# A change to a kernel

A Trainium2 kernel in raw Bass. Each change is traced through the code before it is run; then its result is given, and at the end why.

## The inputs

From the reference program:

~~~python
kernel_name = 'mk_conv_attn_hybrid_d2_conv_nchw768_r4_b6fe8a'
~~~

The reference program's inputs, by name, type and shape:

~~~text
x: float32 [4, 192, 16, 16]
L0_conv_w1: float32 [2, 8, 24, 24]
L0_conv_b1: float32 [2, 8, 24]
L0_conv_w2: float32 [2, 8, 24, 24]
L0_conv_b2: float32 [2, 8, 24]
L1_attn_w_qkv: float32 [192, 576]
L1_attn_b_qkv: float32 [576]
L1_attn_w_proj: float32 [192, 192]
L1_attn_b_proj: float32 [192]
L1_ffn_w_gate: float32 [192, 16]
L1_ffn_expert_bias: float32 [16]
L1_ffn_wg: float32 [16, 192, 384]
L1_ffn_wu: float32 [16, 192, 384]
L1_ffn_wd: float32 [16, 384, 192]
L1_ffn_swg: float32 [192, 384]
L1_ffn_swu: float32 [192, 384]
L1_ffn_swd: float32 [384, 192]
~~~

## The kernel

This version passes the check below. Parts that the changes do not touch are left out, as marked.

~~~python
from contextlib import ExitStack
import numpy as np
import concourse.bass as bass
from concourse import mybir
F32 = mybir.dt.float32
BF16 = mybir.dt.bfloat16
F16 = mybir.dt.float16
F32R = mybir.dt.float32r
I32 = mybir.dt.int32
U32 = mybir.dt.uint32
ALU = mybir.AluOpType
ACT = mybir.ActivationFunctionType
AX = mybir.AxisListType
B, C, H, W = 4, 192, 16, 16
N = H * W
TOK = B * N
# ... lines 17 to 27 left out
HEADS, HD = 12, 16
QUAD = 4
QUADS = HEADS // QUAD
# ... lines 31 to 33 left out
SCALE = HD ** -0.5
# ... lines 35 to 47 left out
MAIN = 37856
LATE = 3
BEFORE = 3
SPECTRAL = 2 * 2 * 768 + 3 * N + 4 * C + 3 * B * C + GROUPS * 2 * GC + 2 * GROUPS * B * MODES + B * (2 * C + IM - GC) + GROUPS * 129 + 4 * MODES
# ... lines 52 to 72 left out
def constants():
# ... lines 74 to 77 left out
    forward = np.concatenate([np.cos(angle), -np.sin(angle)], 1) / np.sqrt(N)
    twice = np.where((k2.ravel() == 0) | (k2.ravel() == W // 2), 1.0, 2.0)[:, None]
    real, imag = twice * np.cos(angle).T / np.sqrt(N), -twice * np.sin(angle).T / np.sqrt(N)
    order = np.arange(N).reshape(N // 4, 4).T.ravel()
    inverse = np.zeros((128, 3, N))
# ... lines 83 to 94 left out
    before = (p[:, None] < p[None, :]) * 1.0
# ... lines 96 to 100 left out
F_IDENT = F_INV + 3 * N
# ... lines 102 to 106 left out
def program(nc, a, out):
    ctx = ExitStack()
    with ctx:
        def sb(name, shape, dt=F32):
            return ctx.enter_context(nc.sbuf_tensor(name, shape, dt))
        def sem(name):
            return ctx.enter_context(nc.semaphore(name))
# ... lines 114 to 123 left out
        before, ones, upto = cb[:, 0:128], cb[:, 128:256], cb[0:E, 256:256 + E]
# ... lines 125 to 130 left out
        v_bias = sb("v_bias", [128, QUADS])[:, :]
        tok = sb("tok", [128, NT, C])
        tok_b = sb("tok_b", [128, NT, C])
        main = sb("main", [128, MAIN])
        at = [0]
        def carve(cols, start=None):
            at[0] = (at[0] if start is None else start) + cols
            assert at[0] <= MAIN, at[0]
            return main[:, at[0] - cols:at[0]]
        img = carve(2 * 768, E * GU - SPECTRAL).rearrange("p (q f) -> p q f", q=2)
        x_res = carve(2 * 768).rearrange("p (q f) -> p q f", q=2)
        inv = carve(3 * N).rearrange("p (k n) -> p k n", k=3)
# ... lines 143 to 146 left out
        assert at[0] <= (E - LATE) * GU
# ... lines 148 to 153 left out
        assert at[0] == E * GU
        wgate = sb("wgate", [128, 3, E])
        carve(0, E * GU + 4 * (GU + DN) + 4 * TILE - 40 * N)
        assert at[0] >= (E - LATE) * GU
        qk_sb = carve(2 * QUADS * 2 * N).rearrange("p (s m n) -> p s m n", s=2 * QUADS, m=2)
        q_shifted = carve(QUADS * N).rearrange("p (s n) -> p s n", s=QUADS)
        negmax = carve(QUADS * 2 * 128).rearrange("p (s q f) -> p s q f", s=QUADS, q=2)
        v_sb = carve(2 * 2 * HEADS * 32).rearrange("p (s k h d) -> p s k h d", s=2, k=2, h=HEADS)
        probs_flat = carve(2 * 8 * N)
        x_base = at[0]
        assert x_base == E * GU + 4 * (GU + DN) + 4 * TILE
        xT = carve(B * 2 * N).rearrange("p (b k n) -> p b k n", b=B, k=2)
# ... lines 166 to 169 left out
        after_xT = at[0]
        probs = probs_flat.rearrange("p (s h k n) -> p s h k n", s=2, h=QUAD, k=2)
        o_sb = carve(2 * 3 * N).rearrange("p (s j n) -> p s j n", s=2, j=3)
        after_o = at[0]
        by_query = carve(N)
        recip = carve(N // 32)
        v_bias_rows = o_sb[:, 0].rearrange("p j n -> p (j n)")[:, 0:QUADS * 128].rearrange("p (j n) -> p j n", j=QUADS)
        den = carve(N)
        stats = carve(NT * 6).rearrange("p (t s) -> p t s", t=NT)
        meanvar = carve(NT * 2).rearrange("p (t s) -> p t s", t=NT)
        std = carve(NT)
        rstd = carve(NT)
        eps_col = sb("eps_col", [128, 1])[:, :]
        warm = sb("warm", [128, 1])[:, :]
        warm_silu = sb("warm_silu", [128, 1])[:, :]
        ended_act = sb("ended_act", [128, 1])[:, :]
# ... lines 186 to 197 stand in the diff
        assert at[0] <= after_o
        is_part = carve(NT * TOPK * 64, after_o).bitcast(F16).rearrange("p (s q) -> p s q", s=NT * TOPK)
        assert at[0] <= xhat_start
        dense = carve(2 * 2 * N, after_xhat).rearrange("p (s m n) -> p s m n", s=2, m=2)
        silu_s = [carve(512, after_xhat), carve(512)]
        weight = carve(NT * TOPK).rearrange("p (t k) -> p t k", t=NT)
        slot_token = carve(32).bitcast(I32)
        slot_pair = carve(32).bitcast(U32)
        expert_i = carve(64).bitcast(I32)
        used_i = carve(2).bitcast(I32)
        tile_used = carve(32)
# ... lines 209 to 216 left out
        temporary = at[0]
# ... lines 218 to 231 left out
        assert at[0] <= MAIN - 4 * C
        xg = carve(2 * C, x_base + B * 2 * N).rearrange("p (s c) -> p s c", s=2)
# ... lines 234 to 236 left out
        assert at[0] <= after_xT
# ... lines 238 to 241 left out
        assert at[0] <= x_base
        y_back = carve(NT * TOPK * C, 0).rearrange("p (t k c) -> p t k c", t=NT, k=TOPK)
        out_T = carve(B * 2 * N).rearrange("p (b k n) -> p b k n", b=B, k=2)
        def read_back(queue, t):
            queue.dma_start(y_back[:, t].rearrange("p k c -> p (k c)"),
                            pair_rows[TOPK * TILE * t:TOPK * TILE * (t + 1), :].rearrange("(p k) c -> p (k c)", k=TOPK)).then_inc(back[t], 16)
        gu_e = lambda e: main[:, bass.ds(e * GU, GU)]
        dn_e = lambda e: down_all[:, bass.ds(e * DN, DN)]
        grid = ctx.enter_context(nc.psum_tensor("grid", [128, QUAD, 512], F32))
        bank = [grid[:, i, :] for i in range(QUAD)] + [ctx.enter_context(nc.psum_tensor(f"bank{i}", [128, 512], F32)) for i in range(QUAD, 8)]
        names = """ld_fwd ld_const ld_w1 ld_w2 ld_res ld_attn ld_qkv ld_shared ld_gu ld_dn
        zeroed w_zeroed w_spread filled eps_set negated
        spec_done spec_act spec_dve hid_done hid_ready y_done y_clipped y_ready img_done img_ready
        tok_done tok_ready tok_b_ready stats_ready mv_ready std_ready rstd_ready xhat_ready
        xT_done xT_ready v_bias_ready v_bias_done out_bias_ready first_done first_ready odd_rows_set dense_done dense_ready v_done v_ready smax_done smax_ready rT_done shift_ready
        st_done exp_ready pv_done by_query_ready recip_ready den_ready norm_ready proj_done attn_ready
        stats2 mv2 refined std2 rstd2 xhat2_ready xhat2_last xhat2_stored x2T_done x2T_ready
        logits_done gap_ready other_ready route member_ready tables_ready rank_done count_done base_done end_done inv_done
        padded_ready ended_ready is_part_ready id_tile_ready experts_done expert_ready used_ready loop_act loop_dve pair_ready slot_pair_ready scattered slot_token_ready
        sg_done su_done silu_s_ready hid_s_ready shared_done shared_ready
        xg_done xgT_ready w_gu_ready w_gu_first w_dn_ready gate_up_done silu_ready hidden_ready hT_done hT_ready down_done y_out_ready
        mixed half_mixed outT_done outT_ready stored""".split()
        S = {n: sem(n) for n in names}
        ld_pix = [sem(f"ld_pix{b}") for b in range(B)]
# ... lines 266 to 271 stand in the diff
            with engine.Fori(1, SURE // 2) as i:
                step(2 * i, 0, i)
                step(2 * i + 1, 1, i)
            step(SURE, 0, SURE // 2)
            used = engine.value_load(used_i[0:1, 0:1], min_val=SURE, max_val=TILES)
            with engine.Fori(SURE // 2, PAIRS - 1) as i:
                with engine.If(used > 2 * i + 1):
                    step(2 * i + 1, 1, i)
                    step(2 * i + 2, 0, i + 1)
            with engine.If(used > TILES - 2):
                for t in range(TILES - 2, TILES):
                    step(t, t % 2, t // 2)
# ... lines 284 to 294 left out
        def out_bank(b):
            return bank[6 if b == B - 1 else 7]
        def max_bank(n, h):
            return bank[h if n == 0 else RING[(2 * n + h - 2) % 3]]
        def score_banks(n):
            i = 2 if n == SPAN - 2 else 0
            return slice(i, i + 2)
        def dense_quads(p):
            return [m for m in (2 * p + 1, 2 * p + 2) if m < B * QUADS]
        def dense_bank(p, form):
            if p == 0:
                return bank[(5, 6)[form]][:, 0:N]
            return bank[6][:, N:2 * N] if form else bank[7][:, 0:N]
# ... lines 308 to 311 left out
        def dense_copies(p):
            quads = dense_quads(p)
            slot = quads[0] % (2 * QUADS)
            together = [slice(0, 2)] if len(quads) == 2 and slot + 1 < 2 * QUADS else [slice(f, f + 1) for f in range(len(quads))]
            return [(forms, part) for forms in together for part in range(2)]
        def value_bank(b, h):
            if b == 0:
                return bank[RING[h]][:, 0:C]
            return bank[6][:, N:N + C] if h else bank[7][:, 0:C]
# ... lines 321 to 328 left out
        def load_blocks(queue, dst, src, sem):
            for k in range(2):
                i, o = slice(BLK * k, BLK * k + BLK), slice(BLK * k, BLK * k + BLK)
                im = slice(IM + BLK * k, IM + BLK * k + BLK)
                block_k = src.rearrange("r (q k) i o -> k r i q o", k=2)[k]
                for r in range(2):
                    queue.dma_start(dst[i, :, r, o], block_k[r]).then_inc(sem, 16)
                    queue.dma_start(dst[im, :, 1 - r, o], block_k[r]).then_inc(sem, 16)
        @block.sync
        def _(sp):
# ... lines 339 to 346 left out
            sp.dma_start(cb[:, :], a["tables_bf16"]).then_inc(S["ld_attn"], 16)
            sp.dma_start(x_res, a["x"].rearrange("b c h w -> (b c h w)")
                         .rearrange("(q p f) -> p q f", q=2, p=128)).then_inc(S["ld_res"], 16)
            for rows, m, start in ((slice(0, 128), 0, 0), (slice(0, 128), 1, C - 128), (slice(64, 128), 2, 128), (slice(0, 64), 2, 0)):
                for part in range(2):
                    sp.dma_start(w_d[rows, m, :, part, :], a["w_qkv"][start:start + rows.stop - rows.start, part * C:(part + 1) * C]
                                 .rearrange("p (j n) -> p j n", j=QUADS)).then_inc(S["ld_qkv"], 16)
            sp.dma_start(w_v[:, 0, :], a["w_qkv"][0:128, 2 * C:3 * C]).then_inc(S["ld_qkv"], 16)
            sp.dma_start(w_v[:, 1, :], a["w_qkv"][C - 128:C, 2 * C:3 * C]).then_inc(S["ld_qkv"], 16)
            sp.dma_start(w_v[64:128, 2, :], a["w_qkv"][128:C, 2 * C:3 * C]).then_inc(S["ld_qkv"], 16)
            sp.dma_start(w_v[0:64, 2, :], a["w_qkv"][0:C - 128, 2 * C:3 * C]).then_inc(S["ld_qkv"], 16)
            sp.wait_ge(S["w_zeroed"], 6)
            with nc.allow_non_contiguous_dma(reason="a bias per row"):
                for part in range(2):
# ... lines 361 to 372 stand in the diff
            sp.dma_start(wgate[:, 2, :], a["expert_bias"].partition_broadcast(128)).then_inc(S["ld_attn"], 16)
            sp.dma_start(shared_gu[:, 0:FF], a["swg"][0:128, :]).then_inc(S["ld_shared"], 16)
            sp.dma_start(shared_gu[:, FF:2 * FF], a["swu"][C - 128:C, :]).then_inc(S["ld_shared"], 16)
            sp.dma_start(shared_gu[64:128, 2 * FF:], a["swg"][128:C, :]).then_inc(S["ld_shared"], 16)
            sp.dma_start(shared_gu[0:64, 2 * FF:], a["swu"][0:C - 128, :]).then_inc(S["ld_shared"], 16)
            sp.dma_start(shared_dn[:, :].rearrange("p (k c) -> p k c", k=FC),
                         a["swd"].rearrange("(k p) c -> p k c", k=FC)).then_inc(S["ld_shared"], 16)
            gu_all = main[:, 0:E * GU].rearrange("p (e g) -> p e g", g=GU)
            def load_gate_up(start, end):
                for cols, rows, src, source_rows in ((slice(0, FF), slice(0, 128), "wg", slice(0, 128)),
                                                     (slice(FF, 2 * FF), slice(0, 128), "wu", slice(C - 128, C)),
                                                     (slice(2 * FF, GU), slice(64, 128), "wg", slice(128, C)),
                                                     (slice(2 * FF, GU), slice(0, 64), "wu", slice(0, C - 128))):
                    sp.dma_start(gu_all[rows, start:end, cols],
                                 a[src][start:end, source_rows, :].rearrange("e p f -> p e f")).then_inc(S["ld_gu"], 16)
            def load_down(start, end):
                sp.dma_start(down_all[:, start * DN:end * DN].rearrange("p (x c) -> p x c", c=C),
                             a["wd"][start:end].rearrange("e f c -> (e f) c").rearrange("(x p) c -> p x c", p=128)).then_inc(S["ld_dn"], 16)
            def spread_rows(p):
                if p == 0:
                    sp.wait_ge(S["odd_rows_set"], 2)
                for forms, part in dense_copies(p):
                    last = dense_quads(p)[forms.stop - 1]
                    slot = last % (2 * QUADS) + 1
                    sp.wait_ge(S["dense_ready"], 2 * p + forms.stop)
                    if last >= 2 * QUADS:
# ... lines 399 to 404 stand in the diff
            sp.wait_ge(S["tok_ready"], B)
            load_down(*DN_GROUPS[1])
# ... lines 407 to 420 stand in the diff
            for t in range(0, NT, 2):
                read_back(sp, t)
            for b in range(B):
                sp.wait_ge(S["outT_ready"], b + 1)
                sp.dma_start(out[b].rearrange("(k p) h w -> p k (h w)", k=2), out_T[0:CH, b]).then_inc(S["stored"], 16)
            sp.wait_ge(S["stored"], 16 * B)
        @block.gpsimd
        def _(pool):
            nc.gpsimd.memset(w1, 0.0).then_inc(S["zeroed"], 1)
            nc.gpsimd.memset(b1, 0.0).then_inc(S["zeroed"], 1)
            nc.gpsimd.memset(w2, 0.0).then_inc(S["zeroed"], 1)
            nc.gpsimd.memset(pix[:, :, 2 * C:], 0.0).then_inc(S["zeroed"], 1)
            pool.wait_ge(S["zeroed"], 4)
            nc.gpsimd.memset(b1[32:IM, :], 1.0).then_inc(S["zeroed"], 1)
            pool.wait_ge(S["zeroed"], 5)
            nc.gpsimd.memset(first_bias[:, 0:1], 0.0).then_inc(S["w_zeroed"], 1)
            nc.gpsimd.memset(first_bias[:, 1:2], 1.0).then_inc(S["w_zeroed"], 1)
            nc.gpsimd.memset(v_bias, 0.0).then_inc(S["w_zeroed"], 1)
            nc.gpsimd.memset(wgate[:, 1, :], 0.0).then_inc(S["w_zeroed"], 1)
            nc.gpsimd.memset(wproj, 0.0).then_inc(S["w_zeroed"], 1)
            nc.gpsimd.memset(w_first, 0.0).then_inc(S["w_zeroed"], 1)
            nc.gpsimd.memset(negmax, 0.0).then_inc(S["filled"], 1)
            nc.gpsimd.memset(v_sb, 1.0).then_inc(S["filled"], 1)
            pool.wait_ge(S["hid_ready"], 2 * GROUPS)
            for part in range(2):
# ... lines 446 to 452 stand in the diff
            nc.gpsimd.tensor_scalar(iota_h, iota, -1.0, None, ALU.mult).then_inc(S["tables_ready"], 1)
            nc.gpsimd.tensor_scalar(first_slot_h, iota[:, 0:32], float(TILE), None, ALU.mult).then_inc(S["tables_ready"], 1)
            nc.gpsimd.tensor_copy(pair_id_h, pair_id).then_inc(S["tables_ready"], 1)
            def store_rows(t):
                pool.dma_start(xhat_rows[128 * t:128 * t + 128, :], xhat2[:, t, :]).then_inc(S["xhat2_stored"], 16)
            refined = [0]
            def refine(instruction):
                refined[0] += 1
                instruction.then_inc(S["refined"], 1)
                pool.wait_ge(S["refined"], refined[0])
            for b in range(B - 1):
                tiles = slice(2 * b, 2 * b + 2)
# ... lines 465 to 523 left out
        def _(act):
# ... lines 525 to 531 left out
            for b in range(B):
                act.wait_ge(S["spec_done"], 2 * b + 1)
                act.activation(spec[:, 0:2, b * MODES:(b + 1) * MODES],
                               bank[2 * b][:, 0:2 * MODES].rearrange("p (q m) -> p q m", q=2), ACT.Copy).then_inc(S["spec_act"], 1)
# ... lines 536 to 541 left out
            act.wait_ge(S["eps_set"], 1)
            act.activation(warm, eps_col, ACT.Sqrt)
            def token_major(s):
                pair, h = s // 2, s % 2
                act.wait_ge(S["tok_done"], s + 1)
                dst = tok[:, 4 * pair + h:4 * pair + h + 3:2, :].rearrange("p b (g i) -> p b g i", i=3)
                src = bank[s][:, 0:3 * 128].rearrange("p (i b g) -> p b g i", i=3, b=2)
                act.activation(dst, src, ACT.Copy).then_inc(S["tok_ready"], 1)
            def deviations(tiles, mv, std_sem):
                act.wait_ge(S[mv], tiles.stop)
                act.activation(std[:, tiles.start:tiles.stop], meanvar[:, tiles.start:tiles.stop, 1], ACT.Sqrt, bias=eps_col).then_inc(S[std_sem], 1)
            def xT_rows(b):
# ... lines 554 to 560 stand in the diff
            def dense_rows(p):
                act.wait_ge(S["dense_done"], p + 1)
                if p >= 2:
                    wait_spread(act, dense_quads(p - 2)[0])
                for form, m in enumerate(dense_quads(p)):
                    j = m % QUADS
                    act.activation(dense[:, p % 2, form, :], dense_bank(p, form), ACT.Identity, bias=dense_bias[:, j:j + 1]).then_inc(S["dense_ready"], 1)
            def values(b):
                if b == 0:
                    act.wait_ge(S["filled"], FILL_SET)
                act.wait_ge(S["v_done"], b + 1)
# ... lines 572 to 578 stand in the diff
            def shared_silu(u):
                act.wait_ge(S["sg_done"], u + 1)
                if u >= 2:
                    act.wait_ge(S["hid_s_ready"], u - 1)
                act.activation(silu_s[u % 2], bank[shared_banks(u)[0]][:, :], ACT.Silu).then_inc(S["silu_s_ready"], 1)
            for s in range(2):
                token_major(s)
            deviations(HALVES[0], "mv_ready", "std_ready")
            for b in range(2):
                xT_rows(b)
            for s in range(2, 4):
                token_major(s)
# ... lines 591 to 597 left out
            for n in range(SPAN):
                b, u, quad = n // UNITS, n % UNITS, n // 2
                act.wait_ge(S["st_done"], n + 1)
                if quad >= 2:
                    act.wait_ge(S["pv_done"], quad - 1)
                act.activation(probs[:, quad % 2, 2 * (n % 2):2 * (n % 2) + 2, :, :].rearrange("p h k n -> p h (k n)"), grid[:, score_banks(n), :], ACT.Exp, scale=SCALE).then_inc(S["exp_ready"], 1)
# ... lines 604 to 619 left out
            def columns(t, p):
# ... lines 621 to 623 left out
                act.activation(xgT[:, p], bank[5][:, 0:256].rearrange("p (k n) -> p k n", k=2), ACT.Copy).then_inc(S["xgT_ready"], 1)
            def expert(t, h):
                return act.value_load(expert_i[0:1, bass.ds(2 * t + h, 1)], min_val=0, max_val=E - 1)
            def down_weights(t, p):
                if not (isinstance(t, int) and t < 2):
                    act.wait_ge(S["down_done"], t - 1)
                for h in range(2):
                    act.activation(w_dn[:, p, h, :], dn_e(expert(t, h)), ACT.Copy).then_inc(S["w_dn_ready"], 1)
# ... lines 632 to 636 left out
            def hidden_columns(t):
# ... lines 638 to 640 left out
                act.activation(hiddenT, bank[4][:, 0:FF], ACT.Copy).then_inc(S["hT_ready"], 1)
# ... lines 642 to 652 left out
            act.wait_ge(S["pv_done"], 3 * B)
            act.wait_ge(S["expert_ready"], 1)
            act.activation(w_gu[:, 0, 1, :], gu_e(expert(0, 1)), ACT.Copy).then_inc(S["w_gu_first"], 1)
# ... lines 656 to 664 left out
            act.activation(ended_act, eps_col, ACT.Copy).then_inc(S["loop_act"], 1)
# ... lines 666 to 671 left out
            for b in range(B):
                act.wait_ge(S["outT_done"], b + 1)
                act.activation(out_T[0:CH, b, :, :], bank[b][0:CH, :].rearrange("p (k n) -> p k n", k=2), ACT.Copy).then_inc(S["outT_ready"], 1)
        @block.vector
        def _(dve):
            vec = nc.vector
            vec.memset(eps_col, EPS).then_inc(S["eps_set"], 1)
            for b in range(B):
                dve.wait_ge(S["spec_done"], 2 * b + 2)
                vec.tensor_copy(spec[:, 2:4, b * MODES:(b + 1) * MODES],
                                bank[2 * b + 1][:, 0:2 * MODES].rearrange("p (q m) -> p q m", q=2)).then_inc(S["spec_dve"], 1)
                if b == 1:
                    for w, loaded, count in ((w1, "ld_w1", 10), (w2, "ld_w2", 9)):
                        dve.wait_ge(S[loaded], 16 * count)
                        vec.tensor_scalar(w[IM:, :, 0, :], w[IM:, :, 0, :], -1.0, None, ALU.mult).then_inc(S["negated"], 1)
            for u, (v, dst) in enumerate(spectrum_units()):
                dve.wait_ge(S["y_done"], u + 1)
                c = clipped[0:v.shape[0], u % 2]
# ... lines 690 to 696 stand in the diff
                                w_d[rows, m, 0, part, :]).then_inc(S["w_spread"], 1)
            vec.tensor_copy(v_bias_rows, v_bias.unsqueeze(2).broadcast_to([128, QUADS, 128])).then_inc(S["v_bias_ready"], 1)
            dve.wait_ge(S["ld_res"], 16)
            def add_input(z):
                pair, jj = z // 2, z % 2
                dve.wait_ge(S["img_done"], z + 1)
                vec.tensor_tensor(img[:, pair, 384 * jj:384 * jj + 384], bank[4 + z][:, 0:384],
                                  x_res[:, pair, 384 * jj:384 * jj + 384], ALU.add).then_inc(S["img_ready"], 1)
            def statistics(tiles, sem_stats, sem_mv, ready):
                for t in tiles:
                    ready(t)
                    vec.bn_stats(stats[:, t, :], tok[:, t, :]).then_inc(S[sem_stats], 1)
# ... lines 709 to 711 left out
            def normal(tiles, dst, part, sem_std, sem_rstd, sem_out):
                dve.wait_ge(S[sem_std], part + 1)
                vec.reciprocal(rstd[:, tiles.start:tiles.stop], std[:, tiles.start:tiles.stop]).then_inc(S[sem_rstd], 1)
# ... lines 715 to 728 left out
            def shift_queries(g):
                dve.wait_ge(S["rT_done"], g + 1)
                if g >= QUADS:
                    dve.wait_ge(S["st_done"], 2 * (g - QUADS) + 2)
                vec.tensor_tensor(q_shifted[:, g % QUADS], bank[5][:, 0:N], qk_sb[:, g % (2 * QUADS), 0], ALU.add).then_inc(S["shift_ready"], 1)
# ... lines 734 to 743 left out
            def top_two(part):
                tiles = LOGIT_PARTS[part]
                sl = slice(tiles.start, tiles.stop)
# ... lines 747 to 750 left out
                for t in tiles:
                    dve.wait_ge(S["route"], steps[0] - len(tiles) + 1)
                    put(vec.max_index(top_i[:, t, :], top[:, t, :], logits[:, t, :]))
                dve.wait_ge(S["route"], steps[0])
                step(vec.tensor_copy(top_f[:, sl], top_i[:, sl, 0:TOPK]))
                step(vec.tensor_tensor(chosen[:, sl], iota[:, 0:E].unsqueeze(1).unsqueeze(1).broadcast_to([128, len(tiles), TOPK, E]),
                                       top_f[:, sl].unsqueeze(3).broadcast_to([128, len(tiles), TOPK, E]), ALU.is_equal))
                vec.tensor_tensor(member[:, sl], chosen[:, sl, 0, :], chosen[:, sl, 1, :], ALU.add).then_inc(S["member_ready"], 1)
            def normalise(quad):
                b, j = quad // QUADS, quad % QUADS
                pv = attend_bank(quad)[:, 0:N]
# ... lines 762 to 768 stand in the diff
                if b >= 2 and j == 0:
                    dve.wait_ge(S["proj_done"], b - 1)
                vec.tensor_tensor(o_sb[:, b % 2, j], pv, den, ALU.mult).then_inc(S["norm_ready"], 1)
            def add_attention(b):
                dve.wait_ge(S["proj_done"], b + 1)
                if b == 0:
                    dve.wait_ge(S["tok_b_ready"], 1)
                vec.tensor_tensor(tok[:, 2 * b:2 * b + 2, :], tok_b[:, 2 * b:2 * b + 2, :],
                                  out_bank(b)[:, 0:2 * C].rearrange("p (h c) -> p h c", h=2), ALU.add).then_inc(S["attn_ready"], 1)
            def statistics_of(b):
                statistics(range(2 * b, 2 * b + 2), "stats2", "mv2", lambda t: dve.wait_ge(S["attn_ready"], t // 2 + 1))
            for z in range(3):
                add_input(z)
            for half in range(2):
                statistics(HALVES[half], "stats_ready", "mv_ready", lambda t: dve.wait_ge(S["tok_ready"], 2 * (t // 4) + t % 2 + 1))
                normal(HALVES[half], xhat, half, "std_ready", "rstd_ready", "xhat_ready")
# ... lines 785 to 791 stand in the diff
            shift_queries(0)
            maxima(2)
            for n in range(SPAN):
                b, u = n // UNITS, n % UNITS
                out = [c for c in range(B - 1) if OUT_AT[c] + 1 == n]
                for c in out:
                    add_attention(c)
                    if c == B - 2:
                        statistics_of(c)
                if n % 2 and n + 1 < SPAN:
                    shift_queries((n + 1) // 2)
                if n + LEAD < SPAN:
# ... lines 804 to 900 left out
            step(vec.reciprocal(weight[:, :, 0], small[:, 2, :]))
# ... lines 902 to 929 left out
        def _(pe):
            mm, tr = nc.tensor.matmul, nc.tensor.transpose
            pe.wait_ge(S["ld_fwd"], 16)
            pe.wait_ge(S["zeroed"], 4)
            for u in range(2 * B):
# ... lines 935 to 937 left out
                for q in range(2):
                    for k in range(2):
                        col = k * C + (2 * (u % 2) + q) * GC
                        for r in range(2):
                            last = mm(bank[u][IM * r:IM * r + IM, q * MODES:(q + 1) * MODES], pix[:, b, col:col + IM],
# ... lines 943 to 945 left out
            for v in range(2 * GROUPS):
# ... lines 947 to 953 left out
                mm(bank[4 + v % 4][:, 0:2 * MODES], w1[:, q, :, :], spec[:, q, bp * 2 * MODES:(bp + 1) * 2 * MODES],
# ... lines 955 to 958 left out
            for u, (dst, _) in enumerate(spectrum_units()):
# ... lines 960 to 963 left out
                for q in range(GROUPS):
                    if k < 2:
                        m = (2 * pair + k) * MODES
                        last = mm(dst[:, 2 * q * GC:2 * (q + 1) * GC], hid[:, q, m:m + MA], w2[:, q, :, :], start=True, stop=True)
                    else:
                        for bb in range(2):
                            m = (2 * pair + bb) * MODES + MA
                            for r in range(2):
                                last = mm(dst[IM * r:IM * r + MB, bb * C + q * GC:bb * C + (q + 1) * GC], hid[:, q, m:m + MB],
# ... lines 973 to 975 left out
            def inverse(z):
# ... lines 977 to 980 left out
                for j in range(2):
                    for k in range(3):
                        for bb in range(2):
                            b, rows = 2 * pair + bb, slice(0, 128 if k == 1 else MA)
                            y = y_high[:, b, :] if k == 1 else y_low[0:MA, b, :, k // 2, :]
                            last = mm(bank[4 + z][64 * bb:64 * bb + 64, j * C:(j + 1) * C], inv[rows, k, (2 * jj + j) * 64:(2 * jj + j) * 64 + 64],
# ... lines 987 to 1008 left out
            def project_first():
# ... lines 1010 to 1012 left out
                dst = (bank[4][:, 0:N], bank[7][:, 0:N])
                for part in range(2):
                    mm(dst[part], w_first[:, part, :], xT[:, 0, part, :], start=True, stop=False)
                for part in range(2):
                    rows = slice(64 - 64 * part, 128 - 64 * part)
                    last = mm(dst[part], w_first[rows, 2, :], xT[rows, 0, 1 - part, :], start=False, stop=True)
                last.then_inc(S["first_done"], 1)
            values_made, dense_made, rows_made, attended = [0], [0], [0], [0]
            def wait_evicted():
                if values_made[0]:
                    pe.wait_ge(S["v_ready"], 2 * values_made[0])
                if dense_made[0]:
                    pe.wait_ge(S["dense_ready"], dense_made[0])
            def project_pair(p):
# ... lines 1027 to 1031 left out
                if p == 5:
                    pe.wait_ge(S["attn_ready"], 1)
                for form, m in enumerate(quads):
                    if form and attended[0]:
                        pe.wait_ge(S["norm_ready"], attended[0])
                    mm(dense_bank(p, form), w_d[:, form, m % QUADS].rearrange("p s n -> p (s n)"), xT[:, m // QUADS, form, :], start=True, stop=False)
                for form, m in enumerate(quads):
                    rows = slice(64 - 64 * form, 128 - 64 * form)
                    last = mm(dense_bank(p, form), w_d[rows, 2, m % QUADS].rearrange("p s n -> p (s n)"), xT[rows, m // QUADS, 1 - form, :], start=False, stop=True)
                last.then_inc(S["dense_done"], 1)
                dense_made[0] += len(quads)
            def project_v(b):
# ... lines 1044 to 1046 left out
                else:
                    wait_evicted()
                if b >= 2:
                    pe.wait_ge(S["attn_ready"], b - 1)
                for h in range(2):
                    if h and attended[0]:
                        pe.wait_ge(S["norm_ready"], attended[0])
                    mm(value_bank(b, h), xT[:, b, h, 128 * h:128 * h + 128], w_v[:, h, :], start=True, stop=False)
                for h in range(2):
                    rows = slice(64 - 64 * h, 128 - 64 * h)
                    last = mm(value_bank(b, h), xT[rows, b, 1 - h, 128 * h:128 * h + 128], w_v[rows, 2, :], start=False, stop=True)
                last.then_inc(S["v_done"], 1)
# ... lines 1059 to 1065 stand in the diff
            def pair_for_max(n, qh):
                g, pair = n // 2, n % 2
                if qh == 0:
                    if g == 0:
                        pe.wait_ge(S["first_ready"], 2)
                    else:
                        wait_spread(pe, g)
                    if n < 2:
                        pe.wait_ge(S["tok_ready"], 2 * n + 2)
                    if n == 1:
                        pe.wait_ge(S["v_ready"], 2)
                for h in range(2):
                    if qh == 0 and 2 * n + h >= 5:
                        pe.wait_ge(S["smax_ready"], 2 * n + h - 2)
                    rows = slice(64 * pair + 32 * h, 64 * pair + 32 * h + 32)
                    last = mm(max_bank(n, h)[:, qh * N:qh * N + N], qk_sb[rows, g % (2 * QUADS), 0, 128 * qh:128 * qh + 128],
# ... lines 1082 to 1095 left out
            def pair_scores(n, kh):
                g, pair = n // 2, n % 2
                if kh == 0:
# ... lines 1099 to 1101 left out
                    elif n == SPAN - 1:
                        pe.wait_ge(S["exp_ready"], n - 1)
                    elif n:
                        pe.wait_ge(S["exp_ready"], n)
                for h in range(2):
                    rows = slice(64 * pair + 32 * h, 64 * pair + 32 * h + 32)
                    last = mm(grid[:, score_banks(n).start + h, kh * N:kh * N + N], qk_sb[rows, g % (2 * QUADS), 1, 128 * kh:128 * kh + 128],
                              q_shifted[rows, g % QUADS, :], start=True, stop=True)
                if kh == 1:
                    last.then_inc(S["st_done"], 1)
            def attend(quad):
                b, j, s = quad // QUADS, quad % QUADS, quad % 2
                pe.wait_ge(S["exp_ready"], 2 * quad + 2)
                wait_evicted()
                attended[0] += 1
                if j == 0:
                    pe.wait_ge(S["v_ready"], 2 * b + 2)
                if quad == B * QUADS - 1:
                    pe.wait_ge(S["attn_ready"], B - 1)
                elif quad:
                    pe.wait_ge(S["norm_ready"], quad)
                for kh in range(2):
                    for h in range(QUAD):
                        last = mm(attend_bank(quad)[32 * h:32 * h + 32, 0:N], v_sb[:, b % 2, kh, QUAD * j + h, :], probs[:, s, h, kh, :],
                                  start=(kh == 0), stop=(kh == 1))
                last.then_inc(S["pv_done"], 1)
            def project_out(b, quads=range(QUADS)):
# ... lines 1129 to 1140 stand in the diff
                                  start=(h == 0 and j == 0), stop=(j == QUADS - 1), skip_group_check=True)
                if QUADS - 1 in quads:
                    last.then_inc(S["proj_done"], 1)
            def tokens_for_experts(b):
                if b == B - 1:
                    pe.wait_ge(S["xhat2_last"], 2)
                    pe.wait_ge(S["x2T_ready"], b)
                else:
                    pe.wait_ge(S["xhat2_ready"], 2 * b + 2)
                if b < 2:
                    wait_evicted()
                    pe.wait_ge(S["attn_ready"], 2 * b + 1)
# ... lines 1153 to 1158 left out
            def gate_logits(part):
# ... lines 1160 to 1169 left out
                else:
                    pe.wait_ge(S["norm_ready"], B * QUADS)
                mm(dst[:, tiles.start:tiles.stop, :], ident, wgate[:, 2, :].unsqueeze(1).broadcast_to([128, len(tiles), E]),
                   start=True, stop=False, skip_group_check=True)
                for t in tiles:
                    for k in range(2):
                        last = mm(dst[:, t, :], x2T[:, t // 2, k, 128 * (t % 2):128 * (t % 2) + 128], wgate[:, k, :],
                                  start=False, stop=(k == 1), skip_group_check=True)
# ... lines 1178 to 1225 left out
            def shared_gate_up(u, images=range(2), phases=range(2)):
                half, f = u // FC, u % FC
                cols = slice(N * images.start, N * images.stop)
                batch = slice(2 * half + images.start, 2 * half + images.stop)
                if 0 in phases:
                    for m in range(2):
                        mm(bank[shared_banks(u)[m]][:, cols], shared_gu[:, m * FF + 128 * f:m * FF + 128 * f + 128],
                           x2T[:, batch, m, :], start=True, stop=False)
                if 1 in phases:
                    for m in range(2):
                        rows = slice(64 - 64 * m, 128 - 64 * m)
                        last = mm(bank[shared_banks(u)[m]][:, cols], shared_gu[rows, 2 * FF + 128 * f:2 * FF + 128 * f + 128],
# ... lines 1238 to 1240 left out
            def shared_down(u, parts=range(FC)):
                for f in parts:
                    for h in range(2):
                        t = 2 * u + h
                        last = mm(shared_down_bank(u)[:, h * C:(h + 1) * C], hid_s[:, f, 128 * (t % 4):128 * (t % 4) + 128],
                                  shared_dn[:, f * C:(f + 1) * C], start=(f == 0 and h == 0), stop=(f == FC - 1), skip_group_check=True)
                if parts.stop == FC:
                    last.then_inc(S["shared_done"], 1)
            def rank_and_count():
                pe.wait_ge(S["member_ready"], len(LOGIT_PARTS))
                rank = bank[5][:, 0:NT * E].rearrange("p (t e) -> p t e", t=NT)
                for t in range(NT):
                    last = mm(bank[4][0:E, 256:384], member[:, t, :], ones, start=(t == 0), stop=(t == NT - 1))
                last.then_inc(S["count_done"], 1)
                mm(rank, before, member, start=True, stop=False, skip_group_check=True)
                for t in range(NT - 1):
                    mm(rank[:, t + 1:, :], ones, member[:, t:t + 1, :].broadcast_to([128, NT - 1 - t, E]),
                       start=False, stop=False, skip_group_check=True)
            def base():
                pe.wait_ge(S["padded_ready"], 1)
                rank = bank[5][:, 0:NT * E].rearrange("p (t e) -> p t e", t=NT)
                mm(rank, padded[0:E, :], before[0:E, 0:E].unsqueeze(1).broadcast_to([E, NT, E]), start=False, stop=True,
                   skip_group_check=True).then_inc(S["base_done"], 1)
                mm(bank[4][0:E, 384:448], upto, padded[0:E, 0:64], start=True, stop=True).then_inc(S["end_done"], 1)
            def slot_tokens():
                pe.wait_ge(S["is_part_ready"], 1)
                pe.wait_ge(S["id_tile_ready"], 1)
                for s in range(NT * TOPK):
                    last = mm(bank[5][:, 128:160], is_part[:, s, :], id_tile[:, s, :], start=(s == 0), stop=(s == NT * TOPK - 1))
                last.then_inc(S["inv_done"], 1)
            def tile_experts():
# ... lines 1272 to 1278 stand in the diff
            project_out(B - 1, range(0, 2))
            project_out(B - 1, range(2, 3))
            shared_gate_up(0, first)
            gate_logits(2)
            tokens_for_experts(3)
            gate_logits(3)
            shared_gate_up(0, second, range(0, 1))
            rank_and_count()
            shared_gate_up(0, second, range(1, 2))
            base()
            shared_gate_up(1)
            pe.wait_ge(S["attn_ready"], B)
# ... lines 1291 to 1308 left out
            def gate_up_low(t, p):
# ... lines 1310 to 1318 left out
                for m in range(2):
                    for h in range(2):
                        mm(bank[2 * m + p][HALF * h:HALF * h + HALF, 0:FF], xgT[:, p, m, HALF * h:HALF * h + HALF],
                           w_gu[:, p, h, m * FF:(m + 1) * FF], start=True, stop=False)
            def gate_up_tail(p):
                for m in range(2):
                    rows = slice(64 - 64 * m, 128 - 64 * m)
                    for h in range(2):
                        last = mm(bank[2 * m + p][HALF * h:HALF * h + HALF, 0:FF], xgT[rows, p, 1 - m, HALF * h:HALF * h + HALF],
# ... lines 1328 to 1336 left out
            def down(t, p):
# ... lines 1338 to 1341 left out
                for f in range(FC):
                    for h in range(2):
                        last = mm(bank[6][HALF * h:HALF * h + HALF, 0:C], hiddenT[:, 128 * f + HALF * h:128 * f + HALF * h + HALF],
# ... lines 1345 to 1388 left out
_NAMES = {"x": "x", "w1": "L0_conv_w1", "b1": "L0_conv_b1", "w2": "L0_conv_w2", "b2": "L0_conv_b2",
          "w_qkv": "L1_attn_w_qkv", "b_qkv": "L1_attn_b_qkv", "w_proj": "L1_attn_w_proj", "b_proj": "L1_attn_b_proj",
# ... lines 1391 to 1398 left out
    arrays.update(tables_f32=tables[0], tables_bf16=tables[1])
# ... lines 1400 to 1403 left out
~~~

## The check

Each version is built for the chip and then run in the instruction-level simulator with its race detector on. The run must end, and the outputs must be finite and agree with the reference within bounds. A version can fail by a data race, a semaphore race, a deadlock, NaN or inf, wrong values, a read of memory that it has not written, or a refusal by the build. The simulator fills memory that was never written with NaN and refuses most reads of bytes that still belong to an earlier tile.

## Change 1, to the kernel above

~~~diff
--- before.py
+++ after.py
@@ -186,12 +186,15 @@
         ended_dve = sb("ended_dve", [128, 1])[:, :]
         w_first = carve(3 * 128).rearrange("p (m n) -> p m n", m=3)
         carve(192)
+        o_rows = carve(2 * N, at[0] - 576).rearrange("p (s n) -> p s n", s=2)
+        carve(64)
         xhat_start = at[0]
         xhat = carve(NT * C).rearrange("p (t c) -> p t c", t=NT)
         after_xhat = at[0]
         carve(0, MAIN - 4 * C)
         wproj = carve(3 * C).rearrange("p (j n) -> p j n", j=3)
         bproj = carve(C)
+        wproj_rows = carve(C, MAIN - 5 * C)
         x2T = carve(B * 2 * N, x_base).rearrange("p (b k n) -> p b k n", b=B, k=2)
         xhat2 = xhat
         hid_s = carve(FC * 512, after_xT).rearrange("p (f n) -> p f n", f=FC)
@@ -266,6 +269,7 @@
         gathered = [sem(f"gathered{p}") for p in range(2)]
         y_stored = [sem(f"y_stored{p}") for p in range(2)]
         back = [sem(f"back{i}") for i in range(NT)]
+        o_moved = [sem(f"o_moved{i}") for i in range(2)]
         spread_qk = [sem(f"spread_qk{i}") for i in range(2)]
         block = ctx.enter_context(nc.Block())
         def loop_pairs(engine, step):
@@ -361,12 +365,9 @@
                     sp.dma_start(first_bias[0:128:2, part:part + 1], a["b_qkv"][part * C:part * C + 64].unsqueeze(1)).then_inc(S["ld_qkv"], 16)
                     sp.dma_start(dense_bias[64 * part:64 * part + 64, :],
                                  a["b_qkv"][part * C:(part + 1) * C].rearrange("(j r) -> r j", j=QUADS)).then_inc(S["ld_qkv"], 16)
-                for r in range(4):
-                    sp.dma_start(v_bias[32 * r:32 * r + HD, :],
-                                 a["b_qkv"][2 * C:3 * C].rearrange("(j r d) -> r d j", r=4, d=HD)[r]).then_inc(S["ld_qkv"], 16)
-            for r in range(4):
-                sp.dma_start(wproj[32 * r:32 * r + HD, :, :],
-                             a["w_proj"].rearrange("(j r d) n -> r d j n", r=4, d=HD)[r]).then_inc(S["ld_attn"], 16)
+                sp.dma_start(v_bias[0:128:2, :], a["b_qkv"][2 * C:3 * C].rearrange("(j r) -> r j", j=QUADS)).then_inc(S["ld_qkv"], 16)
+            sp.dma_start(wproj[0:128:2, :, :], a["w_proj"].rearrange("(j r) n -> r j n", j=QUADS)).then_inc(S["ld_attn"], 16)
+            sp.dma_start(wproj_rows, a["w_proj"][0:128, :]).then_inc(S["ld_attn"], 16)
             sp.dma_start(bproj[:, :], a["b_proj"].partition_broadcast(128)).then_inc(S["ld_attn"], 16)
             sp.dma_start(wgate[:, 0, :], a["w_gate"][0:128, :]).then_inc(S["ld_attn"], 16)
             sp.dma_start(wgate[64:128, 1, :], a["w_gate"][128:C, :]).then_inc(S["ld_attn"], 16)
@@ -399,6 +400,11 @@
                         sp.wait_ge(S["st_done"], 2 * (last - 2 * QUADS) + 2)
                     sp.dma_start(qk_sb[0:128:2, slot - (forms.stop - forms.start):slot, part, :],
                                  dense[64 * part:64 * part + 64, p % 2, forms, :]).then_inc(spread_qk[p % 2], 16)
+            def move_attended(b, j):
+                sp.wait_ge(S["norm_ready"], QUADS * b + j + 1)
+                if b >= 2:
+                    sp.wait_ge(S["proj_done"], b - 1)
+                sp.dma_start(o_rows[64 * j:64 * j + 64, b % 2, :], o_sb[0:128:2, b % 2, j, :]).then_inc(o_moved[b % 2], 16)
             load_gate_up(*GU_GROUPS[0])
             load_down(*DN_GROUPS[0])
             spread_rows(0)
@@ -407,14 +413,20 @@
             spread_rows(1)
             spread_rows(2)
             load_gate_up(*GU_GROUPS[1])
+            move_attended(0, 0)
             spread_rows(3)
             load_gate_up(*GU_GROUPS[2])
+            move_attended(0, 1)
             spread_rows(4)
             load_gate_up(*GU_GROUPS[3])
+            move_attended(1, 0)
             load_down(*DN_GROUPS[2])
+            move_attended(1, 1)
             spread_rows(5)
             load_gate_up(*GU_GROUPS[4])
             load_down(*DN_GROUPS[3])
+            for j in range(2):
+                move_attended(2, j)
             sp.wait_ge(S["st_done"], UNITS * B)
             load_gate_up(*GU_GROUPS[5])
             sp.wait_ge(S["scattered"], 1)
@@ -446,7 +458,7 @@
                 nc.gpsimd.memset(qk_sb[:, 1:, part, :], float(part)).then_inc(S["odd_rows_set"], 1)
             pool.wait_ge(S["out_bias_ready"], 1)
             pool.wait_ge(S["tok_ready"], B)
-            pool.wait_ge(S["ld_attn"], 9 * 16)
+            pool.wait_ge(S["ld_attn"], 7 * 16)
             nc.gpsimd.tensor_tensor(tok_b[:, :, :], tok[:, :, :],
                                     bproj_all[:, :].unsqueeze(1).broadcast_to([128, NT, C]), ALU.add).then_inc(S["tok_b_ready"], 1)
             pool.wait_ge(S["ld_const"], 2 * 16)
@@ -554,7 +566,7 @@
                 act.wait_ge(S["xT_done"], b + 1)
                 act.activation(xT[:, b, :, :], bank[4 + b][:, :].rearrange("p (k n) -> p k n", k=2), ACT.Copy).then_inc(S["xT_ready"], 1)
             def first_queries_keys():
-                act.wait_ge(S["ld_qkv"], 16 * 20)
+                act.wait_ge(S["ld_qkv"], 16 * 17)
                 act.wait_ge(S["first_done"], 1)
                 for part, src in enumerate((bank[4], bank[7])):
                     act.activation(qk_sb[:, 0, part], src[:, 0:N], ACT.Identity, bias=first_bias[:, part:part + 1]).then_inc(S["first_ready"], 1)
@@ -572,7 +584,7 @@
                 if b >= 2:
                     act.wait_ge(S["pv_done"], QUADS * (b - 1))
                 for h in range(2):
-                    act.activation(v_sb[:, b % 2, h, :, 0:HD], value_bank(b, h).rearrange("p (h d) -> p h d", d=HD), ACT.Copy).then_inc(S["v_ready"], 1)
+                    act.activation(v_sb[:, b % 2, h, :, 0::2], value_bank(b, h).rearrange("p (h d) -> p h d", d=HD), ACT.Copy).then_inc(S["v_ready"], 1)
             def tokens_for_experts(b):
                 act.wait_ge(S["x2T_done"], b + 1)
                 act.activation(x2T[:, b, :, :], x2T_bank(b)[:, :].rearrange("p (k n) -> p k n", k=2), ACT.Copy).then_inc(S["x2T_ready"], 1)
@@ -690,7 +702,7 @@
                 vec.tensor_scalar(c, v, LAMBDA, -LAMBDA, ALU.min, ALU.max).then_inc(S["y_clipped"], 1)
                 dve.wait_ge(S["y_clipped"], u + 1)
                 vec.tensor_tensor(dst, v, c, ALU.subtract).then_inc(S["y_ready"], 1)
-            dve.wait_ge(S["ld_qkv"], 16 * 20)
+            dve.wait_ge(S["ld_qkv"], 16 * 17)
             dve.wait_ge(S["w_zeroed"], 6)
             for rows, m, part in ((slice(0, 128), 0, 0), (slice(0, 128), 1, 1), (slice(64, 128), 2, 0), (slice(0, 64), 2, 1)):
                 vec.tensor_copy(w_first[rows, m, :].rearrange("p (x t) -> p x t", t=2)[:, :, 0],
@@ -762,7 +774,7 @@
                 dve.wait_ge(S["pv_done"], quad + 1)
                 vec.transpose(by_query, pv).then_inc(S["by_query_ready"], 1)
                 dve.wait_ge(S["by_query_ready"], quad + 1)
-                vec.reciprocal(recip, by_query[:, HD::32]).then_inc(S["recip_ready"], 1)
+                vec.reciprocal(recip, by_query[:, 1::32]).then_inc(S["recip_ready"], 1)
                 dve.wait_ge(S["recip_ready"], quad + 1)
                 vec.transpose(den, recip.unsqueeze(2).broadcast_to([128, N // 32, 32])).then_inc(S["den_ready"], 1)
                 dve.wait_ge(S["den_ready"], quad + 1)
@@ -785,7 +797,7 @@
                 if half == 0:
                     add_input(3)
                     dve.wait_ge(S["v_bias_done"], 1)
-                    dve.wait_ge(S["ld_attn"], 9 * 16)
+                    dve.wait_ge(S["ld_attn"], 7 * 16)
                     vec.tensor_tensor(bproj_all[:, :], bank[3][:, 0:C], bproj, ALU.add).then_inc(S["out_bias_ready"], 1)
             for n in range(2):
                 maxima(n)
@@ -1059,7 +1071,7 @@
                 values_made[0] += 1
             def out_bias():
                 pe.wait_ge(S["v_bias_ready"], 1)
-                pe.wait_ge(S["ld_attn"], 9 * 16)
+                pe.wait_ge(S["ld_attn"], 7 * 16)
                 for j in range(QUADS):
                     last = mm(bank[3][:, 0:C], v_bias_rows[:, j, :], wproj[:, j, :], start=(j == 0), stop=(j == QUADS - 1))
                 last.then_inc(S["v_bias_done"], 1)
@@ -1129,12 +1141,22 @@
                 pe.wait_ge(S["norm_ready"], QUADS * b + quads.stop)
                 if 0 in quads:
                     if b == 0:
-                        pe.wait_ge(S["ld_attn"], 9 * 16)
+                        pe.wait_ge(S["ld_attn"], 7 * 16)
                     else:
                         pe.wait_ge(S["attn_ready"], b)
                     if b >= 1:
                         pe.wait_ge(S["x2T_ready"], 2 if b == B - 1 else 1)
                     wait_evicted()
+                if b < B - 1:
+                    pe.wait_ge(o_moved[b % 2], 2 * 16 * (b // 2 + 1))
+                    for h in range(2):
+                        cols = slice(128 * h, 128 * h + 128)
+                        mm(out_bank(b)[:, h * C:(h + 1) * C], o_rows[:, b % 2, cols], wproj_rows,
+                           start=(h == 0), stop=False, skip_group_check=True)
+                        last = mm(out_bank(b)[:, h * C:(h + 1) * C], o_sb[:, b % 2, QUADS - 1, cols], wproj[:, QUADS - 1, :],
+                                  start=False, stop=True, skip_group_check=True)
+                    last.then_inc(S["proj_done"], 1)
+                    return
                 for h in range(2):
                     for j in quads:
                         last = mm(out_bank(b)[:, h * C:(h + 1) * C], o_sb[:, b % 2, j, 128 * h:128 * h + 128], wproj[:, j, :],
@@ -1272,7 +1294,7 @@
                 pe.wait_ge(S["ended_ready"], 1)
                 mm(bank[4][0:1, 448:512], ones[0:E, 0:1], ended[0:E, :], start=True, stop=True).then_inc(S["experts_done"], 1)
             pe.wait_ge(S["ld_shared"], 5 * 16)
-            pe.wait_ge(S["ld_attn"], 9 * 16)
+            pe.wait_ge(S["ld_attn"], 7 * 16)
             first, second = range(0, 1), range(1, 2)
             attend(3 * B - 1)
             tokens_for_experts(2)
~~~

### Trace

1. The hunks in order.
- Layout: `o_rows`, 2 slots of 256 columns, at the start of `w_first`. `wproj_rows` takes C columns at `MAIN - 5*C`.
- Semaphores: `o_moved[0..1]`.
- SP loads: `v_bias` and `wproj` go to even rows by one DMA each, plus a load of `wproj_rows`.
- SP: `move_attended` defined, and six calls placed among the spreads and loads.
- Pool, DVE and PE: `ld_attn` threshold 9 to 7. ACT and DVE: `ld_qkv` 20 to 17.
- ACT: `v_sb` written at `0::2`. DVE: the reciprocal reads column 1.
- PE: `project_out` for b < 3 uses `o_rows` with K=128, then `o_sb` j=2.

2. Load counts. `ld_qkv`: 4 x 2 = 8 for `w_d`, 4 for `w_v`, 2 `first_bias`, 2 `dense_bias`, and `v_bias` 4 before, 1 now. That gives 20 before and 17 now. `ld_attn`: tables 1, `wproj` 1, `wproj_rows` 1, `bproj` 1, `wgate` 2, expert bias 1 = 7; before 1+4+1+2+1 = 9. Every printed wait on the totals follows. Each wait is for the full total of its semaphore, so partial completions of sibling DMAs cannot meet it early.

3. Does the even-row layout compute the same thing? Head h of a quad, dim d, sits at column 32h+2d of `v_sb`, so output row 32h+2d = 2(16h+d). `v_sb[..., 0::2]` has 16 columns = HD. Odd columns keep 1.0 from `memset(v_sb, 1.0)`, so the odd rows of P·V hold the denominator. `by_query[:, 1::32]` picks columns 1, 33, ..., 225, eight of them, matching `recip` with N // 32 = 8. The 32x32 block transposes put that row in that column, so the denominator is correct.

4. `wproj[0:128:2]` receives row r of `(j r) n` at partition 2r, shape [64, 3, 192] on both sides, the same index as step 3. Odd rows stay 0 from the Pool memset, and `w_zeroed >= 6` stands before these DMAs. `o_sb` odd rows are finite (sum times reciprocal, 1), and 1 x 0 adds nothing. `v_bias` is placed alike, [64, 3], still inside the non-contiguous permission block.

5. The moved rows. `o_rows[64j:64j+64, b%2]` receives `o_sb[0:128:2, b%2, j]`: 64 partitions, 256 columns each side, stepping partitions through dim 0 as a DMA needs. Row 64j+r meets `wproj_rows` row 64j+r = `w_proj` row 64j+r. The remaining j=2 comes from `o_sb` and `wproj[:, 2]`. Operands are lhsT [128,128], rhs [128,192], output 192 columns in `out_bank`; 384 columns fit one bank.

6. PSUM bits. h=0 starts with start=True and clears the bank's bits; the j=2 matmul adds. h=1 starts with start=False on columns 192..383, whose bits are clear, so it overwrites, then adds. By the Trainium skill's PSUM page one first_mm per bank with disjoint columns is a sound idiom. The earlier code also used start only for h == 0 and j == 0.

7. Where does `o_rows` lie? `w_first` is 384 columns and `carve(192)` follows, 576 in all; `o_rows` starts at at[0]-576, takes 512, and `carve(64)` restores the end, so `xhat_start` does not move. Could the first move overwrite `w_first` while read? `move_attended(0,0)` waits `norm_ready >= 1`, from normalise(0), behind `pv_done >= 1` on attend(0)'s last matmul. The PE's `project_first` matmuls precede it, since quad 0 needs `first_ready`, and matmuls complete in program order. The DVE's writes to `w_first` completed under `w_spread` before that projection.

8. `is_part` also overlaps: it starts at `after_o` and is 1024 columns (8 x 2 x 64), while `w_first` begins at 256+8+256+48+16+8+8 = 600. It depends on the routing of all images, downstream of `attn_ready` 3, which follows `proj_done` 3, the last read of `o_rows`. Its writer is in left-out lines.

9. `o_moved` values. Slot 0: b=0 threshold 32, b=2 threshold 64. Slot 1: b=1 threshold 32. Could moves of b=2 help meet 32 for b=0? They wait `proj_done >= 1`, which project_out(0) gives only after having seen 32. So 32 means both b=0 DMAs are fully landed, and 64 likewise for b=2.

10. Reuse of `o_sb`. normalise(6) waits `proj_done >= 1` at j == 0; project_out(0) had waited 32, so the DMA reads of `o_sb` slot 0 are over. normalise(9) waits `proj_done >= 2`, closing slot 1 the same way. `o_rows` slot 0 is rewritten only after `proj_done >= 1`. Image 3 uses `o_sb` directly. `hid_s` lies over `o_sb` and is written after the shared units, which PE issues behind project_out(3).

11. SP is one in-order stream, so the new waits may create a cycle. move(0,0) needs quad 0 normalised; spreads 0 to 2 have already given quads 1 to 6. spread(3) feeds quads 7 and 8, first used at n=14. move(0,1) needs quad 1 and precedes spread(4).

12. Can project_out(0) block what SP awaits before move(0,1)? spread(3) needs `dense_ready` 8 and `st_done` 2*(8-6)+2 = 6. project_out(0) needs `norm_ready` 3, hence `exp_ready` 6, hence `st_done` 6 already. `dense_ready` 8 needs project_pair(3) ahead of it: printed lines make only p == 5 wait `attn_ready` 1 for bank 7, which fits pairs 1 to 4 standing ahead of project_out(0). `OUT_AT` and the schedule are left out.

13. move(1,0) and move(1,1) wait `norm_ready` 4 and 5, after spread(4) with `st_done` 10. project_out(1) itself needs `norm_ready` 6, so `st_done` 12. spread(5) feeds quad 11, first read at n=22, and quad 4's normalise does not depend on it. move(2,·) waits 7 and 8 after spread(5), which needs `dense_ready` 11 and `st_done` 12; project_out(2) needs `norm_ready` 9. Whether project_pair(5) precedes it is in left-out lines, though quad 11's maxima come LEAD units before n=22. No cycle shows in the printed lines.

14. Early return in `project_out`: harmless if calls for b < 3 take all three quads; the only printed calls with a sub-range are for B-1, which skips that branch. The calls for b < 3 are left out.

15. `wproj_rows` occupies `MAIN-960..MAIN-768`. The assertion below still allows temporaries up to `MAIN - 4*C`. A temporary or table reaching into these 192 columns early would race with the DMA or spoil image weights. The carves at lines 209 to 231 are left out, so the total cannot be formed. Late routing scratch alone would come after project_out(2).

16. Weighing: counts, layout, PSUM flags, slot reuse and SP order close. The riskiest new access is the write of `o_rows` over `w_first`, closed by `sp.wait_ge(S["norm_ready"], QUADS * b + j + 1)`. The unseen overlap at `MAIN - 5*C` and the unseen PE schedule are the residual risks. A pass is forecast.

Verdict before the run: it passes the check (chance of passing: 79 in 100).

### Result

The version passed the check. It also gave the right result on a Trainium2 chip.

## Why change 1 passed

A near version failed with a semaphore race:

~~~text
SemaphoreRace: SP (I-153) increments semaphore 157:o_moved from 32 to 48 and is not ordered after PE (I-2920)'s wait for it >= 32, which can be met by SP (I-129) (incremented it to 16), SP (I-141) (incremented it to 32) and also by SP (I-141) (incremented it to 32) and this update: on hardware the wait may pass after either.
~~~

From that version to this one:

~~~diff
--- before.py
+++ after.py
@@ -258,5 +258,5 @@
         tok_done tok_ready tok_b_ready stats_ready mv_ready std_ready rstd_ready xhat_ready
         xT_done xT_ready v_bias_ready v_bias_done out_bias_ready first_done first_ready odd_rows_set dense_done dense_ready v_done v_ready smax_done smax_ready rT_done shift_ready
-        st_done exp_ready pv_done by_query_ready recip_ready den_ready norm_ready o_moved proj_done attn_ready
+        st_done exp_ready pv_done by_query_ready recip_ready den_ready norm_ready proj_done attn_ready
         stats2 mv2 refined std2 rstd2 xhat2_ready xhat2_last xhat2_stored x2T_done x2T_ready
         logits_done gap_ready other_ready route member_ready tables_ready rank_done count_done base_done end_done inv_done
@@ -270,4 +270,5 @@
         y_stored = [sem(f"y_stored{p}") for p in range(2)]
         back = [sem(f"back{i}") for i in range(NT)]
+        o_moved = [sem(f"o_moved{i}") for i in range(2)]
         spread_qk = [sem(f"spread_qk{i}") for i in range(2)]
         block = ctx.enter_context(nc.Block())
@@ -404,5 +405,5 @@
                 if b >= 2:
                     sp.wait_ge(S["proj_done"], b - 1)
-                sp.dma_start(o_rows[64 * j:64 * j + 64, b % 2, :], o_sb[0:128:2, b % 2, j, :]).then_inc(S["o_moved"], 16)
+                sp.dma_start(o_rows[64 * j:64 * j + 64, b % 2, :], o_sb[0:128:2, b % 2, j, :]).then_inc(o_moved[b % 2], 16)
             load_gate_up(*GU_GROUPS[0])
             load_down(*DN_GROUPS[0])
@@ -1148,5 +1149,5 @@
                     wait_evicted()
                 if b < B - 1:
-                    pe.wait_ge(S["o_moved"], 2 * 16 * (b + 1))
+                    pe.wait_ge(o_moved[b % 2], 2 * 16 * (b // 2 + 1))
                     for h in range(2):
                         cols = slice(128 * h, 128 * h + 128)
~~~

The easiest place to break is the wait in `project_out` for the two DMAs that fill `o_rows`. With the near version's single `S["o_moved"]`, image 0 waited for 32. The moves of image 1 have no `proj_done` wait, because `if b >= 2` skips them. The message says SP I-129 and I-141 bring the semaphore to 16 and 32. SP I-153, likely `move_attended(1, 0)`, brings it to 48 and is not ordered after PE I-2920's wait for 32. A DMA's 16 increments are separate completions (the Trainium skill's DMA page), so early ones from I-153 could stand in for missing ones of I-141. PE would then read unfinished rows of `o_rows`.

The passing version uses `.then_inc(o_moved[b % 2], 16)` and `pe.wait_ge(o_moved[b % 2], 2 * 16 * (b // 2 + 1))`. Slot 1 only ever carries image 1's two moves. Slot 0 serves images 0 and 2, and image 2's moves first pass `sp.wait_ge(S["proj_done"], b - 1)`, which is 1. PE signals that only after it has passed its wait for 32. So 32, and later 64, can be met only by the full set. The rule comes from the message, and the DMA page gives the same reason.

The trace in hindsight. The forecast was right. Step 9 decided it: it asked whether image 2's moves could meet image 0's 32 and closed that with `proj_done >= 1`. Step 10 closed the reuse of `o_sb` with the same chain. Two side remarks are false: step 11's "first used at n=14" and step 13's "first read at n=22". `pair_for_max` reads `qk_sb` for the maxima LEAD units ahead, and `shift_queries((n + 1) // 2)` reads it one unit ahead, so quads 7 and 11 are read earlier than that. The moves those steps discuss wait for quads that need no later spread, and image 2's moves also for `proj_done >= 1`, from project_out(0), whose own moves stand ahead of them on SP, so their conclusions stand. Steps 8, 12, 13, 14 and 15 leaned on left-out lines: the writer of `is_part`, `OUT_AT` and the order of the pairs, the calls for b < 3, and the carves near `MAIN - 5*C`. The pass settles those doubts for the simulated run: no overlap, cycle or bad early return was reported. The correct chip result shows that the run ended with right values there. The near version on a chip: not run.

To carry over. When a DMA stream over two slots is waited for by count, check for each wait that no later DMA on the same semaphore can start before the wait has passed or the increments it counts have all arrived; here one semaphore per slot, with the reuse held behind the consumer's signal, gives that.
